# A change to a kernel

A Trainium2 kernel in raw Bass. Each change is traced through the code before it is run; then its result is given, and at the end why.

## The inputs

The reference program's inputs, by name, type and shape:

~~~text
x: float32 [6250, 64]
src: int32 [206250]
dst: int32 [206250]
edge_attr_32: float32 [206250, 32]
L0_gnn_u: float32 [256, 32]
L0_gnn_W1: float32 [96, 64]
L0_gnn_b1: float32 [64]
L0_gnn_W2: float32 [160, 64]
L0_gnn_b2: float32 [64]
L1_gnn_W0: float32 [64, 64]
L1_gnn_b0: float32 [64]
L1_gnn_W1: float32 [64, 64]
L1_gnn_b1: float32 [64]
L1_gnn_W2: float32 [64, 64]
L1_gnn_b2: float32 [64]
L3_gnn_W1: float32 [64, 64]
L3_gnn_b1: float32 [64]
L3_gnn_W2: float32 [64, 64]
L3_gnn_b2: float32 [64]
L3_gnn_W3: float32 [64, 64]
L3_gnn_b3: float32 [64]
~~~

## The kernel

This version passes the check below. Parts that the changes do not touch are left out, as marked.

~~~python
from contextlib import ExitStack
import concourse.bass as bass
from concourse import mybir
P = 128
N = 6250
E = 206250
D = 64
FE = 32
FG = 32
NB = -(-N // P)
NP = NB * P
LAST = N - (NB - 1) * P
GT = 4
UN = 4
T = -(-E // (P * GT * UN)) * GT * UN
NG = T // GT
EP = P * T
PADNODE = 8191
ROW = D + 4
C_SLO, C_DLO, C_SRC, C_DST = D, D + 1, D + 2, D + 3
CAP = P
J = NB + 1
SLOTS = NP * J
OVB = SLOTS
ROWS = SLOTS + EP
BIG = 1.0e6
PARTS = 3
ZW = PARTS * D
# ... lines 29 to 34 stand in the diff
I32 = mybir.dt.int32
ALU = mybir.AluOpType
ACT = mybir.ActivationFunctionType
AX = mybir.AxisListType.X
class Names:
    pass
class Chain:
    def __init__(self, eng, sem, base):
        self.eng, self.sem, self.base, self.n = eng, sem, base, 0
    def __call__(self, ins, apart=False):
        self.n += 1
        ins.then_inc(self.sem, 1)
        (wait_apart if apart else wait)(self.eng, self.sem, self.base + self.n)
def looped(eng, count, unroll, body):
    for n in range(min(unroll, count)):
        body(n, n)
    rounds = count // unroll
    if rounds > 2:
        with eng.Fori(1, rounds) as i:
            for q in range(unroll):
                body(i * unroll + q, q)
    else:
        for n in range(unroll, rounds * unroll):
            body(n, n % unroll)
    for n in range(max(rounds, 1) * unroll, count):
        body(n, n % unroll)
def wait(eng, sem, value):
    if isinstance(value, int) and value <= 0:
        return
    eng.wait_ge(sem, value)
def wait_apart(eng, sem, value):
    if isinstance(value, int):
        return wait(eng, sem, value)
    value = eng.to_reg(value)
    eng.wait_ge(sem, 1)
    eng.wait_ge(sem, value)
def build(nc, t):
    with ExitStack() as ctx:
        k = Names()
        k.inp = t
        def sb(name, shape, dt=F32):
            return ctx.enter_context(nc.sbuf_tensor(name, shape, dt))
        k.sem = lambda name: ctx.enter_context(nc.semaphore(name))
        k.bank = [ctx.enter_context(nc.psum_tensor(f"bank{i}", [P, 512], F32)) for i in range(8)]
        k.rows_d = nc.dram_tensor("rows_d", (ROWS, ROW), F32, kind="Internal").ap()
        k.a_d = nc.dram_tensor("a_d", (NB, P, J * P), BF16, kind="Internal").ap()
        k.at_d = nc.dram_tensor("at_d", (NB, P, J * P), BF16, kind="Internal").ap()
        k.z_d = nc.dram_tensor("z_d", (NP, D), F32, kind="Internal").ap()
# ... lines 83 to 90 stand in the diff
        k.z3b = sb("z3b", [P, NB, PARTS, D], BF16)
        k.deg = sb("deg", [P, NB])
        k.degov = sb("degov", [P, NB])
        k.degp = sb("degp", [P, SG, NB])
        k.dinv1 = sb("dinv1", [P, NB])
        k.dinv3 = sb("dinv3", [P, NB])
        k.dtmp = sb("dtmp", [P, NB])
        k.iota = sb("iota", [P, P])
        k.ident = sb("ident", [P, P])
# ... lines 100 to 104 left out
        k.epsc = sb("epsc", [P, 1])
# ... lines 106 to 115 left out
        k.bias = sb("bias", [P, 8, D])
        k.cat = sb("cat", [P, 2, P])
        k.catT = sb("catT", [P, P])
        k.lin_in = sb("lin_in", [P, 2, D])
        k.linT = sb("linT", [D, P])
        k.aggt = sb("aggt", [P, 2, D])
        k.st6 = sb("st6", [P, 6])
        k.mv = sb("mv", [P, 2])
        k.std = sb("std", [P, 1])
        k.rstd = sb("rstd", [P, 1])
        k.rem = sb("rem", [P, D])
        k.outb = sb("outb", [P, 2, D])
        k.nov = sb("nov", [P, 1], I32)
        k.ovmeta = sb("ovmeta", [1, 2], I32)
        k.ovrow = sb("ovrow", [1, D])
# ... lines 131 to 137 stand in the diff
        k.ab = sb("ab", [P, 2, GT, P], BF16)
        k.abT = sb("abT", [P, 2, GT, P], BF16)
        k.run = sb("run", [P, D], BF16)
        k.intra = sb("intra", [P, 2, GT])
        k.junk = sb("junk", [P, GT * P], BF16)
        k.pick = sb("pick", [P, GT, D])
        k.sel = sb("sel", [P, GT])
        k.rank = sb("rank", [P, GT])
# ... lines 146 to 157 left out
def layer_norm(dve, act_sem, std_sem, count, link, k, src, dst):
    link(dve.bn_stats(k.st6[:, :], src), apart=True)
    dve.bn_aggr(k.mv[:, :], k.st6[:, :]).then_inc(act_sem, 1)
    dve.wait_ge(std_sem, count)
    link(dve.reciprocal(k.rstd[:, :], k.std[:, :]))
    link(dve.tensor_scalar(dst, src, k.mv[:, 0:1], k.rstd[:, 0:1], ALU.subtract, ALU.mult))
    return dve.tensor_scalar(dst, dst, 0.0, None, ALU.max)
def split3(pool, link, z, rem, parts):
    link(pool.tensor_copy(parts[0], z), apart=True)
    link(pool.tensor_tensor(rem, z, parts[0], ALU.subtract), apart=True)
    link(pool.tensor_copy(parts[1], rem), apart=True)
    return pool.tensor_tensor(parts[2], rem, parts[1], ALU.subtract)
def block_of(tile, b):
    return tile[:, bass.ds(b, 1), :].rearrange("p o f -> p (o f)")
def parts_of(tile, b):
    return [tile[:, bass.ds(b, 1), i, :].rearrange("p o f -> p (o f)") for i in range(PARTS)]
def node_rows(dram):
    return dram.rearrange("(b p) f -> p b f", p=P)
def prologue(nc, k):
    words = k.arena[:, :]
# ... lines 178 to 189 left out
    tr, mm, cps = k.bank[0], k.bank[1:3], k.bank[3]
# ... lines 191 to 193 left out
    with nc.Block() as block:
        @block.sync
        def _(sp):
            x = k.inp["x"]
            sp.wait_ge(s["p_zero"], 1)
            sp.dma_start(k.xres[:, 0:NB - 1, :], x[0:(NB - 1) * P].rearrange("(b p) f -> p b f", p=P)
                         ).then_inc(s["p_x"], 16)
            sp.dma_start(k.xres[0:LAST, NB - 1, :], x[(NB - 1) * P:N]).then_inc(s["p_x"], 16)
            sp.dma_start(k.srci, k.inp["src"]).then_inc(s["p_idx"], 16)
            sp.dma_start(k.dsti, k.inp["dst"]).then_inc(s["p_idx"], 16)
            sp.dma_start(k.w1n[:, :], k.inp["L0_gnn_W1"][0:D]).then_inc(s["p_w"], 16)
            for j in range(GT):
                sp.dma_start(k.w1e4[FE * j:FE * (j + 1), j, :], k.inp["L0_gnn_W1"][D:D + FE]).then_inc(s["p_w"], 16)
            sp.dma_start(k.w2na[:, :], k.inp["L0_gnn_W2"][0:P]).then_inc(s["p_w"], 16)
            sp.dma_start(k.w2u[:, :], k.inp["L0_gnn_W2"][P:P + FG]).then_inc(s["p_w"], 16)
            sp.dma_start(k.u0[:, :], k.inp["u0_in"]).then_inc(s["p_w"], 16)
            for i, w in enumerate((k.inp["L1_gnn_W0"], k.inp["L1_gnn_W1"], k.inp["L1_gnn_W2"], k.inp["L3_gnn_W1"], k.inp["L3_gnn_W2"])):
                sp.dma_start(k.wl[:, i, :], w).then_inc(s["p_w"], 16)
            for i, b in enumerate((k.inp["L0_gnn_b1"], k.inp["L0_gnn_b2"], k.inp["L1_gnn_b0"], k.inp["L1_gnn_b1"], k.inp["L1_gnn_b2"],
                                   k.inp["L3_gnn_b1"], k.inp["L3_gnn_b2"], k.inp["L3_gnn_b3"])):
                sp.dma_start(k.bias[:, i, :], b.partition_broadcast(P)).then_inc(s["p_w"], 16)
            sp.dma_start(k.w3[:, :], k.inp["L3_gnn_W3"]).then_inc(s["p_w"], 16)
            sp.wait_ge(s["p_slot"], 2)
# ... lines 217 to 219 left out
            sp.dma_start(node_rows(k.ov_d), k.ovf[:, :, :]).then_inc(s["p_clear"], 16)
            with nc.allow_non_contiguous_dma(reason="one word per node"):
                sp.dma_start(k.degov_d.rearrange("(b p) f -> p (b f)", p=P), k.degov[:, :]).then_inc(s["p_clear"], 16)
            sp.wait_ge(s["p_clear"], 16 * (NB + 2))
        @block.gpsimd
        def _(pool):
# ... lines 226 to 239 left out
            def split(b, q):
                wait_apart(pool, s["p_z"], b + 1)
                sub = Chain(pool, s["p_split"], 4 * b)
                sub(split3(pool, sub, block_of(k.zf, b), k.rem[:, :], parts_of(k.z3a, b)))
            looped(pool, NB, 2, split)
        @block.tensor
        def _(pe):
# ... lines 247 to 250 left out
            def step(b, q):
                wait_apart(pe, s["p_in"], b + 1)
                pe.transpose(tr[0:D, 0:P], k.lin_in[:, q, :], k.ident[:, :]).then_inc(s["p_tr"], 1)
                pe.wait_ge(s["p_trs"], b + 1)
                pe.matmul(mm[q][:, 0:D], k.linT[:, :], k.w1n[:, :], start=True, stop=True
                          ).then_inc(s["p_mm"], 1)
            looped(pe, NB, 2, step)
        @block.scalar
        def _(act):
            act.wait_ge(s["p_slot"], 2)
            def step(b, q):
                act.wait_ge(s["p_ln"], b + 1)
                act.activation(k.std[:, :], k.mv[:, 1:2], ACT.Sqrt, bias=k.epsc[:, :]).then_inc(s["p_std"], 1)
                act.wait_ge(s["p_tr"], b + 1)
                act.copy(k.linT[:, :], tr[0:D, 0:P]).then_inc(s["p_trs"], 1)
            looped(act, NB, 2, step)
        @block.vector
        def _(dve):
            link = Chain(dve, s["p_c"], 0)
            link(dve.memset(k.w1e4[:, :, :], 0.0))
            dve.memset(k.xres[:, NB - 1, :], 0.0).then_inc(s["p_zero"], 1)
            link(dve.memset(k.slotrow, 0.0))
            dve.memset(k.slotrow.rearrange("p (j c) -> p j c", c=ROW)[:, :, C_SLO:C_DLO + 1], -1.0
# ... lines 274 to 279 stand in the diff
            dve.memset(k.ovseen[:, :, :], 0.0)
            dve.memset(k.agg0[:, :, :], 0.0)
            dve.memset(k.degov[:, :], 0.0).then_inc(s["p_slot"], 1)
            dve.wait_ge(s["p_idx"], 32)
            link(dve.memset(k.ab_val[:, 2 * T:], 0.0))
            for c, v in ((0, k.srci), (1, k.dsti)):
                tmp = k.pos0.bitcast(I32)
                link(dve.tensor_copy(metai[:, :, 2 + c], v))
                link(dve.tensor_scalar(tmp, v, 7, None, ALU.logical_shift_right))
                link(dve.tensor_copy(abv[:, 0:T, c], tmp))
                link(dve.tensor_scalar(tmp, v, P - 1, None, ALU.bitwise_and))
                link(dve.tensor_copy(meta[:, :, c], tmp))
            a, b = abv[:, 0:T, 0], abv[:, 0:T, 1]
            link(dve.tensor_tensor(k.cap, a, b, ALU.is_equal))
            link(dve.tensor_scalar(k.cap, k.cap, float(CAPD - CAPO), float(CAPO), ALU.mult, ALU.add))
            link(dve.tensor_scalar(k.hop, a, float(NB), BIG, ALU.is_ge, ALU.mult))
            link(dve.tensor_tensor(k.cap, k.cap, k.hop, ALU.add))
            link(dve.scalar_tensor_tensor(k.pos0, b, float(P * J), k.hop, ALU.mult, ALU.add))
            link(dve.tensor_tensor(k.pos0, k.pos0, a, ALU.add))
            link(dve.tensor_scalar(k.hop, a, -1.0, float(NB - P * J), ALU.mult, ALU.add))
            dve.wait_ge(s["p_w"], 16 * WLOADS)
            dve.tensor_copy(k.u0b[:, :], k.u0[:, 0:1].to_broadcast([FG, P])).then_inc(s["p_u"], 1)
            dve.wait_ge(s["p_c2"], 1)
            link(dve.tensor_tensor(k.c2[:, :], cps[:, 0:D], k.bias[:, 1, :], ALU.add))
            dve.wait_ge(s["p_x"], 32)
            first = link.n
            def norm(b, q):
                sub = Chain(dve, s["p_c"], first + 4 * b)
                ins = layer_norm(dve, s["p_ln"], s["p_std"], b + 1, sub, k, block_of(k.xres, b), block_of(k.h0, b))
                sub(ins, apart=True)
                wait_apart(dve, s["p_tr"], b - 1)
                dve.tensor_copy(k.lin_in[:, q, :], block_of(k.h0, b)).then_inc(s["p_in"], 1)
            def table(b, q):
                dve.wait_ge(s["p_mm"], b + 1)
                dve.tensor_tensor(block_of(k.zf, b), mm[q][:, 0:D], k.bias[:, 0, :], ALU.add
                                  ).then_inc(s["p_z"], 1)
            def step(b, q):
                norm(b, q)
                if not (isinstance(b, int) and b == 0):
                    table(b - 1, 1 - q)
            looped(dve, NB, 2, step)
            table(NB - 1, (NB - 1) % 2)
def bucket_stage(nc, k):
    loaded = [k.sem(f"attr_loaded{q}") for q in range(UN)]
# ... lines 324 to 328 left out
    LINKS, FLINKS = 5, 4
# ... lines 330 to 340 left out
    with nc.Block() as block:
        @block.sync
        def _(sp):
            def load(n, u):
                wait(sp, s["projected"], n - UN + 1)
                sp.dma_start(k.attrT[:, u, :], k.inp["attr_T"][bass.ds(n, 1), :, :].rearrange("o p c -> p (o c)")
                             ).then_inc(loaded[u], 16)
            looped(sp, NG, UN, load)
            for u in range(UN):
                sp.wait_ge(scattered[u], 16 * GT * (NG // UN))
# ... lines 351 to 363 left out
        def _(pe):
            def turn(n, q):
                pe.wait_ge(s["onehot"], n + 1)
                wait(pe, s["onehot_ts"], n)
                for j in range(GT):
                    ins = pe.transpose(turned[:, j, :], k.ab[:, q, j, :], k.identb[:, :])
                ins.then_inc(s["onehot_t"], 1)
# ... lines 371 to 380 left out
            def step(n, u):
                q = u % 2
                pe.wait_ge(s["onehot_ts"], n + 1)
                for j in range(GT):
                    if j != shared - 1:
                        last = max(j + 1, shared) - GT
# ... lines 387 to 398 left out
                for j in range(GT):
                    ins = pe.matmul(counts(q), k.ab[:, q, j, :], k.ab[:, q, j, D:2 * D],
# ... lines 401 to 408 left out
        def _(act):
            def keep(n, q):
                wait(act, s["counted"], n - 1)
                act.wait_ge(s["onehot_t"], n + 1)
                act.copy(k.abT[:, q, :, :], turned).then_inc(s["onehot_ts"], 1)
            def step(n, u):
                q = u % 2
                wait(act, s["over"], n - 1)
                for j in range(GT):
                    if j:
                        act.wait_ge(s["intra"], GT * n + j)
                    act.wait_ge(s["same"], GT * n + max(j + 1, shared))
                    act.activation(k.junk[:, 0:(j + 1) * P], same[j], ACT.Relu, bias=k.minus1[:, :],
                                   accum_out=k.intra[:, q, j:j + 1]).then_inc(s["intra"], 1)
                keep(n + 1, 1 - q)
                act.wait_ge(s["projected"], n + 1)
                wait(act, scattered[u], slot_free(n, u))
                act.copy(k.rowbuf[:, u, :, 0:D], q_ps.rearrange("p (j f) -> p j f", j=GT)).then_inc(s["q_kept"], 1)
# ... lines 427 to 440 left out
                def link(ins):
                    ins.then_inc(s["b_c"], 1)
# ... lines 443 to 498 left out
def edge_buffers(k):
    table = k.z3b[:, :, :, :].rearrange("p b i f -> p (b i f)").bitcast(F32)
    def taker(space):
        at = [0]
        def take(shape, dt):
# ... lines 504 to 506 left out
            words = n if dt == F32 else n // 2
            part = space[:, at[0]:at[0] + words]
# ... lines 509 to 514 left out
    k.strip = take((EU, J, ROW), F32)
# ... lines 516 to 526 left out
def edge_stage(nc, k):
    edge_buffers(k)
    strip = [k.sem(f"strip{q}") for q in range(EU)]
# ... lines 530 to 551 left out
    last = (NB - 1, (NB - 1) % EU, SG - 1)
    with nc.Block() as block:
        @block.sync
        def _(sp):
            def load(b, r):
                src = k.rows_d[bass.ds(b * (P * J), P * J), :] if not isinstance(b, int) else \
                    k.rows_d[b * P * J:(b + 1) * P * J]
                src = src.rearrange("(p j) c -> p j c", p=P)
                for lo, hi in zip(cuts, cuts[1:]):
                    sp.dma_start(k.strip[:, r, lo:hi, :], src[:, lo:hi, :]).then_inc(strip[r], 16)
            def step(b, r, more=True):
                for g in range(SG):
                    t = group(b, r, g)
                    sp.wait_ge(s["a_kept"], t.n + 1)
                    sp.dma_start(k.a_d[bass.ds(b, 1), :, GT * P * g:GT * P * g + t.m * P].rearrange("o p c -> p (o c)"),
                                 k.atile[:, g, 0:t.m, :].rearrange("p j c -> p (j c)")).then_inc(a_out[g], 16)
                    sp.wait_ge(s["at_kept"], t.n + 1)
                    cols = bass.ds(b * P, P)
                    own = t.m if g < SG - 1 else t.m - 1
                    sp.dma_start(k.at_d[GT * g:GT * g + own, :, cols].rearrange("a p c -> p a c"),
                                 k.attile[:, g, 0:own, :]).then_inc(at_out[g], 16)
                    if g == SG - 1:
                        sp.dma_start(k.at_d[bass.ds(b, 1), :, NB * P:J * P].rearrange("o p c -> p (o c)"),
                                     k.attile[:, g, t.m - 1, :]).then_inc(at_out[g], 16)
                if more:
                    sp.wait_ge(s["presum"], SG * b + SG)
                    load(b + EU, r)
# ... lines 579 to 587 left out
        def _(pe):
            def front(t):
                wait_apart(pe, s["lanes"], t.n + 1)
                wait(pe, s["d_t"], t.n)
                for j in range(t.m):
                    ins = pe.transpose(d_t[:, j, :], k.oh[:, t.g, j, 1, :], k.identb[:, :])
                ins.then_inc(s["turned"], 1)
                wait(pe, s["a_kept"], t.n)
                for j in range(t.m):
                    ins = pe.matmul(a_ps[:, j * P:(j + 1) * P], k.oh[:, t.g, j, 0, :], k.oh[:, t.g, j, 1, :],
# ... lines 598 to 600 left out
                for j in range(t.m):
                    ins = pe.matmul(at_ps[:, j * P:(j + 1) * P], k.oh[:, t.g, j, 1, :], k.oh[:, t.g, j, 0, :],
                                    start=True, stop=True)
                ins.then_inc(s["at_sum"], 1)
            def gather(t):
                if t is None:
                    return
                table = parts_of(k.z3a, t.b)
                pe.wait_ge(s["d_t"], t.n + 1)
                wait(pe, s["presum"], t.n - EU + 1)
                for j in range(t.m):
                    out = gat(t.q)[:, j * D:(j + 1) * D]
                    for i in range(PARTS):
                        ins = pe.matmul(out, k.dT[:, t.q, j, :], table[i], start=(i == 0), stop=(i == PARTS - 1))
                ins.then_inc(s["gathered"], 1)
            def total(t):
# ... lines 617 to 621 left out
                for j in range(t.m):
                    ins = pe.matmul(tot(t.q)[:, j, :], k.ohf[:, t.q, j, :], k.msg[:, t.q, j, :], start=True, stop=True)
                ins.then_inc(s["summed"], 1)
            def step(b, r):
                for g in range(SG):
                    front(group(b, r, g))
                    gather(group(b, r, g, 1))
                    total(group(b, r, g, 2))
# ... lines 630 to 634 left out
        def _(act):
# ... lines 636 to 642 left out
            def step(b, r):
                for g in range(SG):
                    t = group(b, r, g)
                    act.wait_ge(s["turned"], t.n + 1)
                    wait(act, s["gathered"], t.n - EU + 1)
                    act.copy(k.dT[:, t.q, 0:t.m, :], d_t[:, 0:t.m, :]).then_inc(s["d_t"], 1)
                    act.wait_ge(s["a_sum"], t.n + 1)
                    wait(act, a_out[g], b * 16)
                    act.copy(k.atile[:, g, 0:t.m, :].rearrange("p j c -> p (j c)"), a_ps[:, 0:t.m * P]
                             ).then_inc(s["a_kept"], 1)
                    act.wait_ge(s["at_sum"], t.n + 1)
                    wait(act, at_out[g], b * (32 if g == SG - 1 else 16))
                    act.activation(k.attile[:, g, 0:t.m, :].rearrange("p j c -> p (j c)"), at_ps[:, 0:t.m * P],
                                   ACT.Copy, accum_out=k.degp[:, g, bass.ds(b, 1)]).then_inc(s["at_kept"], 1)
                    message(group(b, r, g, 1))
# ... lines 658 to 660 left out
        def _(pool):
            def lanes(t):
                pool.wait_ge(s["lanes"], t.n + 1)
                wait(pool, s["summed"], t.n - EU + 1)
                own = k.oh[:, t.g, 0:t.m, 0, :]
                pool.tensor_tensor(k.ohf[:, t.q, 0:t.m, :], own, own, ALU.mult).then_inc(s["lanes_f"], 1)
            def step(b, r):
                for g in range(SG):
                    lanes(group(b, r, g))
            looped(pool, NB, EU, step)
        @block.vector
        def _(dve):
            def lanes(t):
                if t is None:
                    return
                if t.g == 0:
                    dve.wait_ge(strip[t.r], strip_loaded(t.b, t.r))
                wait(dve, s["at_sum"], t.n - SG + 1)
                wait(dve, s["lanes_f"], t.n - SG + 1)
                val = k.strip[:, t.r, GT * t.g:GT * t.g + t.m, C_SLO:C_DLO + 1]
                dve.tensor_tensor(k.oh[:, t.g, 0:t.m, :, :],
                                  k.iota[:, :].unsqueeze(1).unsqueeze(1).to_broadcast([P, t.m, 2, P]),
                                  val.unsqueeze(3).to_broadcast([P, t.m, 2, P]), ALU.is_equal).then_inc(s["lanes"], 1)
            def presum(t):
# ... lines 685 to 687 left out
                wait(dve, s["message"], t.n - EU + 1)
                dve.tensor_tensor(k.presum[:, t.q, 0:t.m, :], gat(t.q)[:, 0:t.m * D].rearrange("p (j f) -> p j f", f=D),
                                  k.strip[:, t.r, GT * t.g:GT * t.g + t.m, 0:D], ALU.add).then_inc(s["presum"], 1)
            def add(t):
# ... lines 692 to 694 left out
                wait(dve, s["added"], t.n)
                if t.g < SG - 1:
                    own = k.agg0[:, GT * t.g:GT * t.g + t.m, :]
                    dve.tensor_tensor(own, tot(t.q)[:, 0:t.m, :], own, ALU.add).then_inc(s["added"], 1)
                else:
                    link = Chain(dve, s["e_c"], t.b)
                    own = k.agg0[:, GT * t.g:GT * t.g + t.m - 1, :]
                    link(dve.tensor_tensor(own, tot(t.q)[:, 0:t.m - 1, :], own, ALU.add))
                    own = block_of(k.agg0, t.b)
                    dve.tensor_tensor(own, tot(t.q)[:, t.m - 1, :], own, ALU.add).then_inc(s["added"], 1)
            def step(b, r):
                for g in range(SG):
                    lanes(group(b, r, g, -1))
                    presum(group(b, r, g, 1))
                    add(group(b, r, g, 3))
            lanes(group(0, 0, 0))
            looped(dve, NB, EU, step)
            presum(group(*last))
            for back in (2, 1, 0):
                add(group(*last, back))
def drained(pool, sem):
    pool.wait_ge(sem, 16)
    pool.dma_reset(range(sem.num, sem.num + 1))
    pool.sem_clear(sem)
def overflow_ends(pool, k, i, sem):
    pool.dma_start(k.ovmeta[:, :], k.rows_d[bass.ds(i + OVB, 1), C_SRC:C_DST + 1].bitcast(I32)).then_inc(sem, 16)
    drained(pool, sem)
    return pool.value_load(k.ovmeta[0:1, 0:1]), pool.value_load(k.ovmeta[0:1, 1:2])
def overflow_sum(pool, k, sem, transposed):
    nov = pool.value_load(k.nov[0:1, 0:1])
    with pool.If(nov > 0):
        pool.dma_start(node_rows(k.z_d), k.zf[:, :, :]).then_inc(sem, 16)
        drained(pool, sem)
        with pool.Fori(0, nov) as i:
            src, dst = overflow_ends(pool, k, i, sem)
            frm, to = (dst, src) if transposed else (src, dst)
            pool.dma_start(k.ov_d[bass.ds(to, 1), :], k.z_d[bass.ds(frm, 1), :], accum_op=ALU.add).then_inc(sem, 16)
            drained(pool, sem)
        overflow_take(pool, k, sem)
# ... lines 734 to 747 stand in the diff
            def link(ins):
                ins.then_inc(step, 1)
                pool.wait_ge(step, 1)
                pool.sem_clear(step)
            nov = pool.value_load(k.nov[0:1, 0:1])
            with pool.If(nov > 0):
                pool.dma_start(node_rows(k.z_d), k.zf[:, :, :]).then_inc(sem, 16)
                drained(pool, sem)
                with pool.Fori(0, nov) as i:
                    src, dst = overflow_ends(pool, k, i, sem)
                    pool.dma_start(k.ovrow[:, :], k.rows_d[bass.ds(i + OVB, 1), 0:D]).then_inc(sem, 16)
                    drained(pool, sem)
                    pool.dma_start(k.ovp[:, :], k.z_d[bass.ds(dst, 1), :]).then_inc(sem, 16)
                    drained(pool, sem)
                    link(pool.tensor_tensor(k.ovmsg[:, :], k.ovrow[:, :], k.ovp[:, :], ALU.add))
                    link(pool.tensor_scalar(k.ovmsg[:, :], k.ovmsg[:, :], 0.0, None, ALU.max))
                    pool.dma_start(k.ov_d[bass.ds(src, 1), :], k.ovmsg[:, :], accum_op=ALU.add).then_inc(sem, 16)
                    drained(pool, sem)
                    pool.dma_start(k.degov_d[bass.ds(dst, 1), :], k.one1[:, :], accum_op=ALU.add).then_inc(sem, 16)
                    drained(pool, sem)
                pool.dma_start(k.ovf[:, :, :], node_rows(k.ov_d)).then_inc(sem, 16)
# ... lines 769 to 773 left out
                pool.dma_start(node_rows(k.ov_d), k.zf[:, :, :]).then_inc(sem, 16)
                drained(pool, sem)
def node_stage(nc, k):
    s = {n: k.sem(n) for n in ("n_cat", "n_tr", "n_trs", "n_mm", "n_ln", "n_std", "n_in", "n_tr2", "n_trs2", "n_mm2",
                               "n_z", "n_split", "n_c", "n_deg", "n_root", "n_root3")}
    tr, tr2, mm, mm2 = k.bank[0], k.bank[1], k.bank[2:4], k.bank[4:6]
    w0 = k.wl[:, 0, :]
    with nc.Block() as block:
        @block.tensor
        def _(pe):
            def first(b, q):
                pe.wait_ge(s["n_cat"], b + 1)
                pe.transpose(tr[:, 0:P], k.cat[:, q, :], k.ident[:, :]).then_inc(s["n_tr"], 1)
# ... lines 787 to 789 left out
            def second(b, q):
                wait_apart(pe, s["n_in"], b + 1)
                pe.transpose(tr2[0:D, 0:P], k.lin_in[:, q, :], k.ident[:, :]).then_inc(s["n_tr2"], 1)
# ... lines 793 to 795 left out
            def step(b, q):
                first(b, q)
                if not (isinstance(b, int) and b == 0):
                    second(b - 1, 1 - q)
# ... lines 800 to 802 left out
        def _(act):
            act.wait_ge(s["n_deg"], 1)
            act.activation(k.dinv1[:, :], k.dtmp[:, :], ACT.Sqrt).then_inc(s["n_root"], 1)
            act.wait_ge(s["n_deg"], 2)
            act.activation(k.dinv3[:, :], k.degp[:, 0, :], ACT.Sqrt).then_inc(s["n_root"], 1)
            def first(b):
                act.wait_ge(s["n_tr"], b + 1)
                act.copy(k.catT[:, :], tr[:, 0:P]).then_inc(s["n_trs"], 1)
            def second(b):
                act.wait_ge(s["n_ln"], b + 1)
                act.activation(k.std[:, :], k.mv[:, 1:2], ACT.Sqrt, bias=k.epsc[:, :]).then_inc(s["n_std"], 1)
                act.wait_ge(s["n_tr2"], b + 1)
                act.copy(k.linT[:, :], tr2[0:D, 0:P]).then_inc(s["n_trs2"], 1)
            def step(b, q):
                first(b)
                if not (isinstance(b, int) and b == 0):
                    second(b - 1)
# ... lines 820 to 822 left out
        def _(dve):
# ... lines 824 to 827 left out
            dve.tensor_scalar(k.degp[:, 0, :], k.deg[:, :], 1.0, None, ALU.add).then_inc(s["n_deg"], 1)
# ... lines 829 to 839 left out
            def update(b, q):
                sub = Chain(dve, s["n_c"], start + 5 * b)
# ... lines 842 to 846 left out
                ins = layer_norm(dve, s["n_ln"], s["n_std"], b + 1, sub, k, x, k.lin_in[:, q, :])
                ins.then_inc(s["n_in"], 1)
            def table(b, q):
                dve.wait_ge(s["n_mm2"], b + 1)
                dve.tensor_scalar(block_of(k.zf, b), mm2[q][:, 0:D], k.dinv1[:, bass.ds(b, 1)], None,
                                  ALU.mult).then_inc(s["n_z"], 1)
            def step(b, u):
                q = u % 2
                gather(b, q)
                if not (isinstance(b, int) and b == 0):
                    update(b - 1, 1 - q)
                if not (isinstance(b, int) and b <= 1):
                    table(b - 2, q)
            looped(dve, NB, 4, step)
            update(NB - 1, (NB - 1) % 2)
            table(NB - 2, (NB - 2) % 2)
            table(NB - 1, (NB - 1) % 2)
        @block.gpsimd
        def _(pool):
            def split(b, q):
                wait_apart(pool, s["n_z"], b + 1)
                sub = Chain(pool, s["n_split"], 4 * b)
                sub(split3(pool, sub, block_of(k.zf, b), k.rem[:, :], parts_of(k.z3b, b)))
            looped(pool, NB, 2, split)
def layers(nc, k):
    gcn1 = dict(matrix="a", dinv=k.dinv1, loop=False)
    gcn3 = dict(matrix="a", dinv=k.dinv3, loop=True)
    plan = [
        dict(gcn1, bias=2, then="linear", w=k.wl[:, 1, :], out_dinv=k.dinv1),
        dict(gcn1, bias=3, then="linear", w=k.wl[:, 2, :], out_dinv=k.dinv1),
        dict(gcn1, bias=4, then="norm"),
        dict(matrix="at", dinv=None, loop=False, bias=None, then="norm linear", w=k.wl[:, 3, :], out_dinv=k.dinv3),
        dict(gcn3, bias=5, then="linear", w=k.wl[:, 4, :], out_dinv=k.dinv3),
# ... lines 880 to 1020 stand in the diff
_INS = ["x", "L0_gnn_W1", "L0_gnn_W2", "L1_gnn_W0", "L1_gnn_W1", "L1_gnn_W2", "L3_gnn_W1", "L3_gnn_W2", "L3_gnn_W3",
        "L0_gnn_b1", "L0_gnn_b2", "L1_gnn_b0", "L1_gnn_b1", "L1_gnn_b2", "L3_gnn_b1", "L3_gnn_b2", "L3_gnn_b3"]
def kernel(**inputs):
    import numpy as np
    import concourse.bacc as bacc
    from concourse.bass_utils import run_bass_kernel_spmd
    arrays = {name: np.ascontiguousarray(inputs[name]) for name in _INS}
    for name in ("src", "dst"):
        padded = np.full((EP,), PADNODE, np.int32)
        padded[:E] = np.asarray(inputs[name])
        arrays[name] = padded.reshape(P, T)
    attrs = np.zeros((EP, FE), np.float32)
# ... lines 1033 to 1035 left out
    arrays["u0_in"] = np.ascontiguousarray(np.asarray(inputs["L0_gnn_u"])[0:1].T)
# ... lines 1037 to 1043 left out
~~~

## The check

Each version is built for the chip and then run in the instruction-level simulator with its race detector on. The run must end, and the outputs must be finite and agree with the reference within bounds. A version can fail by a data race, a semaphore race, a deadlock, NaN or inf, wrong values, a read of memory that it has not written, or a refusal by the build. The simulator fills memory that was never written with NaN and refuses most reads of bytes that still belong to an earlier tile.

## Change 1, to the kernel above

~~~diff
--- before.py
+++ after.py
@@ -29,6 +29,7 @@
 SG = -(-J // GT)
 EU = 2
 NS = 4
+TAIL = 3
 EPS = 1e-5
 F32 = mybir.dt.float32
 BF16 = mybir.dt.bfloat16
@@ -83,8 +84,10 @@
         k.ov_d = nc.dram_tensor("ov_d", (NP, D), F32, kind="Internal").ap()
         k.degov_d = nc.dram_tensor("degov_d", (NP, 1), F32, kind="Internal").ap()
         k.xres = sb("xres", [P, NB, D])
-        k.h0 = sb("h0", [P, NB, D])
-        k.agg0 = sb("agg0", [P, NB, D])
+        k.strip_h = sb("strip_h", [P, J * P], BF16)
+        k.strip_agg = sb("strip_agg", [P, J * P], BF16)
+        k.h0 = k.strip_h[:, :].bitcast(F32)[:, 0:NB * D].rearrange("p (b f) -> p b f", f=D)
+        k.agg0 = k.strip_agg[:, :].bitcast(F32)[:, 0:NB * D].rearrange("p (b f) -> p b f", f=D)
         k.zf = sb("zf", [P, NB, D])
         k.ovf = sb("ovf", [P, NB, D])
         k.z3a = sb("z3a", [P, NB, PARTS, D], BF16)
@@ -131,7 +134,8 @@
         k.ovmsg = sb("ovmsg", [1, D])
         k.ovp = sb("ovp", [1, D])
         k.one1 = sb("one1", [1, 1])
-        words = max(12 * T + 64, EU * J * ROW + 2 * SG * GT * P, NS * J * P // 2)
+        k.zeros = sb("zeros", [P, D])
+        words = max(12 * T + 64, EU * J * ROW + 2 * SG * GT * P, (2 * NS - 2) * J * P // 2)
         k.arena = sb("arena", [P, words])
         k.rowbuf = sb("rowbuf", [P, UN, GT, ROW])
         k.attrT = sb("attrT", [P, UN, P])
@@ -274,6 +278,7 @@
                        ).then_inc(s["p_slot"], 1)
             dve.memset(k.ovf[:, :, :], 0.0)
             dve.memset(k.epsc[:, :], EPS)
+            dve.memset(k.zeros[:, :], 0.0)
             dve.memset(k.minus1[:, :], -1.0)
             dve.memset(k.run[:, :], 0.0)
             dve.memset(k.ones4[:, :], 1.0)
@@ -734,14 +739,10 @@
 def overflow_take(pool, k, sem):
     pool.dma_start(k.ovf[:, :, :], node_rows(k.ov_d)).then_inc(sem, 16)
     drained(pool, sem)
-    pool.memset(k.h0[:, :, :], 0.0).then_inc(k.s_ovz, 1)
-    pool.wait_ge(k.s_ovz, 1)
-    pool.sem_clear(k.s_ovz)
-    pool.dma_start(node_rows(k.ov_d), k.h0[:, :, :]).then_inc(sem, 16)
+    pool.dma_start(node_rows(k.ov_d), k.zeros[:, :].unsqueeze(1).to_broadcast([P, NB, D])).then_inc(sem, 16)
     drained(pool, sem)
 def first_overflow(nc, k):
     sem, step = k.sem("ov_dma"), k.sem("ov_step")
-    k.s_ovz = k.sem("ov_zero")
     with nc.Block() as block:
         @block.gpsimd
         def _(pool):
@@ -880,141 +881,181 @@
         dict(gcn3, bias=6, then="linear", w=k.w3[:, :], out_dinv=k.dinv3),
         dict(gcn3, bias=7, then="out"),
     ]
-    s = {n: k.sem("l_" + n) for n in ("ov", "sum", "ready", "tr", "trs", "mm", "z", "split", "ln", "std", "ovdma")}
-    strip, out = [k.sem(f"l_strip{q}") for q in range(NS)], [k.sem(f"l_out{q}") for q in range(2)]
-    linear = norms = 0
+    linear = norms = resident_loads = 0
     for n, spec in enumerate(plan):
-        layer(nc, k, s, strip, out, n, spec, linear * NB, norms * NB)
-        linear += "linear" in spec["then"]
-        norms += "norm" in spec["then"]
-def layer(nc, k, s, strip, out, n, spec, lin0, ln0):
-    strips = k.arena[:, 0:NS * J * P // 2].bitcast(BF16).rearrange("p (s j c) -> p s j c", s=NS, j=J)
-    matrix = k.a_d if spec["matrix"] == "a" else k.at_d
-    z3, z3n = (k.z3b, k.z3a) if n % 2 == 0 else (k.z3a, k.z3b)
-    n0 = n * NB
-    has_linear, has_norm, is_out = "linear" in spec["then"], "norm" in spec["then"], spec["then"] == "out"
-    chain, splits = k.sem(f"l_c{n}"), k.sem(f"l_k{n}")
-    acc, tr, mm = k.bank[0:2], k.bank[2], k.bank[3:5]
-    def slot_base(q):
-        return 16 * n * len(range(q, NB, NS))
+        spec["n"], spec["n0"], spec["lin0"], spec["ln0"] = n, n * NB, linear * NB, norms * NB
+        spec["has_linear"], spec["has_norm"], spec["is_out"] = (x in spec["then"] for x in ("linear", "norm", "out"))
+        spec["fresh"] = n == 0 or spec["matrix"] != plan[n - 1]["matrix"]
+        resident_loads += spec["fresh"]
+        spec["resident_loads"] = resident_loads
+        linear += spec["has_linear"]
+        norms += spec["has_norm"]
+    s = {n: k.sem("l_" + n) for n in ("ov", "sum", "ready", "tr", "trs", "mm", "z", "ln", "std", "ovdma")}
+    loaded, out = [k.sem(f"l_strip{q}") for q in range(NS)], [k.sem(f"l_out{q}") for q in range(2)]
+    kept = [k.sem(f"l_kept{b}") for b in range(NS)]
+    chain, splits = [k.sem(f"l_c{n}") for n in range(len(plan))], [k.sem(f"l_k{n}") for n in range(len(plan))]
+    arena = k.arena[:, 0:(2 * NS - 2) * J * P // 2].bitcast(BF16).rearrange("p (s j) -> p s j", s=2 * NS - 2)
+    stream = [arena[:, q, :] for q in range(NS)]
+    stay = [arena[:, NS, :], arena[:, NS + 1, :], k.strip_h[:, :], k.strip_agg[:, :]]
+    acc, tr, mm = k.bank[0:4] + k.bank[7:8], k.bank[4], k.bank[5:7]
+    def acc_of(b, u):
+        return acc[4 if isinstance(b, int) and b == NB - 1 else u][:, 0:ZW]
+    def streamed(q):
+        return len(range(NS + q, NB, NS))
     with nc.Block() as block:
         @block.sync
         def _(sp):
-            def load(b, q):
-                sp.dma_start(strips[:, q, :, :].rearrange("p j c -> p (j c)"),
-                             matrix[bass.ds(b, 1), :, :].rearrange("o p c -> p (o c)")).then_inc(strip[q], 16)
-            def step(b, q):
-                sp.wait_ge(s["sum"], n0 + b + 1)
-                load(b + NS, q)
-            for b in range(NS):
-                load(b, b)
-            looped(sp, NB - NS, NS, step)
+            for spec in plan:
+                n0 = spec["n0"]
+                matrix = k.a_d if spec["matrix"] == "a" else k.at_d
+                def load(b, to, sem):
+                    sp.dma_start(to, matrix[bass.ds(b, 1), :, :].rearrange("o p c -> p (o c)")).then_inc(sem, 16)
+                if spec["fresh"]:
+                    for b in range(NS):
+                        wait(sp, s["sum"], n0 - NB + b + 1)
+                        load(b, stay[b], kept[b])
+                for q in range(NS):
+                    last = NS + q + NS * (streamed(q) - 1)
+                    wait(sp, s["sum"], n0 - NB + last + 1)
+                    load(NS + q, stream[q], loaded[q])
+                def step(b, q):
+                    sp.wait_ge(s["sum"], n0 + b + NS + 1)
+                    load(b + 2 * NS, stream[q], loaded[q])
+                looped(sp, NB - 2 * NS, NS, step)
         @block.tensor
         def _(pe):
-            def half(b, u, lo, hi):
-                for a in range(lo, hi):
-                    rhs = z3[:, a, :, :] if a < NB else z3[:, bass.ds(b, 1), :, :].rearrange("p o i f -> p (o i) f")
-                    ins = pe.matmul(acc[u % 2][:, 0:ZW], strips[:, u, a, :], rhs.rearrange("p i f -> p (i f)"),
-                                    start=(a == 0), stop=(a == J - 1))
-                return ins
-            def turn(b, q):
-                wait_apart(pe, s["ready"], n0 + b + 1)
-                pe.transpose(tr[0:D, 0:P], k.lin_in[:, q, :], k.ident[:, :]).then_inc(s["tr"], 1)
-            def linear(b, q):
-                pe.wait_ge(s["trs"], lin0 + b + 1)
-                pe.matmul(mm[q][:, 0:D], k.linT[:, :], spec["w"], start=True, stop=True).then_inc(s["mm"], 1)
-            def step(b, u):
-                pe.wait_ge(strip[u], slot_base(u) + (16 * (b // NS) + 16 if isinstance(b, int)
-                                                       else (b - u) * (16 // NS) + 16))
-                wait(pe, s["ready"], n0 + b - 1 if not (isinstance(b, int) and b < 2) else 0)
-                prev = has_linear and not (isinstance(b, int) and b == 0)
-                half(b, u, 0, J // 2)
-                if prev:
+            for spec in plan:
+                n, n0, lin0 = spec["n"], spec["n0"], spec["lin0"]
+                z3 = k.z3b if n % 2 == 0 else k.z3a
+                def part(b, u, lo, hi):
+                    strip = stay[b] if isinstance(b, int) and b < NS else stream[u]
+                    for a in range(lo, hi):
+                        rhs = z3[:, a, :, :] if a < NB else z3[:, bass.ds(b, 1), :, :].rearrange("p o i f -> p (o i) f")
+                        ins = pe.matmul(acc_of(b, u), strip[:, a * P:(a + 1) * P], rhs.rearrange("p i f -> p (i f)"),
+                                        start=(a == 0), stop=(a == J - 1))
+                    return ins
+                def turn(b, q):
+                    if spec["has_linear"]:
+                        wait_apart(pe, s["ready"], n0 + b + 1)
+                        pe.transpose(tr[0:D, 0:P], k.lin_in[:, q, :], k.ident[:, :]).then_inc(s["tr"], 1)
+                def linear(b, q):
+                    if spec["has_linear"]:
+                        pe.wait_ge(s["trs"], lin0 + b + 1)
+                        pe.matmul(mm[q][:, 0:D], k.linT[:, :], spec["w"], start=True, stop=True).then_inc(s["mm"], 1)
+                def strip_there(b, u):
+                    if isinstance(b, int) and b < NS:
+                        pe.wait_ge(kept[b], 16 * spec["resident_loads"])
+                    else:
+                        pe.wait_ge(loaded[u], 16 * n * streamed(u) + (16 * (b // NS) if isinstance(b, int)
+                                                                      else (b - u) * (16 // NS)))
+                def step(b, u):
+                    if isinstance(b, int) and b < 2:
+                        return
+                    strip_there(b, u)
+                    if not (isinstance(b, int) and b < NS):
+                        pe.wait_ge(s["ready"], n0 + b - NS + 1)
+                    if isinstance(b, int) and b == 2:
+                        part(b, u, 0, J // 4)
+                        turn(0, 0)
+                        part(b, u, J // 4, J // 2)
+                        linear(0, 0)
+                    else:
+                        part(b, u, 0, J // 2)
                     turn(b - 1, (u - 1) % 2)
-                half(b, u, J // 2, J).then_inc(s["sum"], 1)
-                if prev:
+                    part(b, u, J // 2, J).then_inc(s["sum"], 1)
                     linear(b - 1, (u - 1) % 2)
-            looped(pe, NB, NS, step)
-            if has_linear:
+                wait(pe, splits[n - 1], 4 * (NB - TAIL) if n else 0)
+                for b in (0, 1):
+                    strip_there(b, b)
+                    part(b, b, 0, NB - TAIL)
+                wait(pe, splits[n - 1], 4 * NB if n else 0)
+                for b in (0, 1):
+                    part(b, b, NB - TAIL, J).then_inc(s["sum"], 1)
+                looped(pe, NB, NS, step)
                 turn(NB - 1, (NB - 1) % 2)
                 linear(NB - 1, (NB - 1) % 2)
         @block.scalar
         def _(act):
-            def root(b):
-                act.wait_ge(s["ln"], ln0 + b + 1)
-                act.activation(k.std[:, :], k.mv[:, 1:2], ACT.Sqrt, bias=k.epsc[:, :]).then_inc(s["std"], 1)
-            def keep(b):
-                act.wait_ge(s["tr"], lin0 + b + 1)
-                act.copy(k.linT[:, :], tr[0:D, 0:P]).then_inc(s["trs"], 1)
-            def step(b, q):
-                if has_norm:
-                    root(b)
-                if has_linear:
-                    keep(b)
-            def store(b, q, rows):
-                act.wait_ge(s["ready"], n0 + b + 1)
-                act.dma_start(k.inp["out"][bass.ds(b * P, rows), :], k.outb[0:rows, q, :]).then_inc(out[q], 16)
-            if is_out:
-                looped(act, NB - 1, 2, lambda b, q: store(b, q, P))
-                store(NB - 1, (NB - 1) % 2, LAST)
-                for q in range(2):
-                    act.wait_ge(out[q], 16 * len(range(q, NB, 2)))
-            elif has_norm or has_linear:
-                looped(act, NB, 2, step)
+            for spec in plan:
+                n0, lin0, ln0 = spec["n0"], spec["lin0"], spec["ln0"]
+                def step(b, q):
+                    if spec["has_norm"]:
+                        act.wait_ge(s["ln"], ln0 + b + 1)
+                        act.activation(k.std[:, :], k.mv[:, 1:2], ACT.Sqrt, bias=k.epsc[:, :]).then_inc(s["std"], 1)
+                    if spec["has_linear"]:
+                        act.wait_ge(s["tr"], lin0 + b + 1)
+                        act.copy(k.linT[:, :], tr[0:D, 0:P]).then_inc(s["trs"], 1)
+                def store(b, q, rows):
+                    act.wait_ge(s["ready"], n0 + b + 1)
+                    act.dma_start(k.inp["out"][bass.ds(b * P, rows), :], k.outb[0:rows, q, :]).then_inc(out[q], 16)
+                if spec["is_out"]:
+                    looped(act, NB - 1, 2, lambda b, q: store(b, q, P))
+                    store(NB - 1, (NB - 1) % 2, LAST)
+                    for q in range(2):
+                        act.wait_ge(out[q], 16 * len(range(q, NB, 2)))
+                else:
+                    looped(act, NB, 2, step)
         @block.vector
         def _(dve):
-            LINKS = 2 + spec["loop"] + (spec["dinv"] is not None) + 4 * has_norm
-            def epilogue(b, q):
-                link = Chain(dve, chain, b * LINKS)
-                own = bass.ds(b, 1)
-                x, agg = block_of(k.xres, b), k.aggt[:, q, :]
-                dve.wait_ge(s["sum"], n0 + b + 1)
-                link(dve.tensor_reduce(agg, acc[q][:, 0:ZW].rearrange("p (i f) -> p f i", i=PARTS), AX, ALU.add))
-                if isinstance(b, int) and b == 0:
-                    dve.wait_ge(s["ov"], n + 1)
-                link(dve.tensor_tensor(agg, agg, block_of(k.ovf, b), ALU.add))
-                if spec["loop"]:
-                    link(dve.tensor_tensor(agg, agg, block_of(k.zf, b), ALU.add))
-                if spec["dinv"] is not None:
-                    link(dve.scalar_tensor_tensor(agg, agg, spec["dinv"][:, own], k.bias[:, spec["bias"], :],
-                                                  ALU.mult, ALU.add))
-                if is_out:
-                    wait(dve, out[q], 16 * (b // 2) if isinstance(b, int) else (b - q) * 8)
-                    dve.tensor_tensor(k.outb[:, q, :], agg, x, ALU.add).then_inc(s["ready"], 1)
-                elif not has_norm:
-                    dve.tensor_scalar(k.lin_in[:, q, :], agg, 0.0, None, ALU.max).then_inc(s["ready"], 1)
-                else:
+            for spec in plan:
+                n, n0, lin0, ln0 = spec["n"], spec["n0"], spec["lin0"], spec["ln0"]
+                links = 2 + spec["loop"] + (spec["dinv"] is not None) + 4 * spec["has_norm"]
+                def epilogue(b, u):
+                    q = u % 2
+                    link = Chain(dve, chain[n], b * links)
+                    own = bass.ds(b, 1)
+                    x, agg = block_of(k.xres, b), k.aggt[:, q, :]
+                    dve.wait_ge(s["sum"], n0 + b + 1)
+                    link(dve.tensor_reduce(agg, acc_of(b, u).rearrange("p (i f) -> p f i", i=PARTS), AX, ALU.add))
+                    if isinstance(b, int) and b == 0:
+                        dve.wait_ge(s["ov"], n + 1)
+                    link(dve.tensor_tensor(agg, agg, block_of(k.ovf, b), ALU.add))
+                    if spec["loop"]:
+                        link(dve.tensor_tensor(agg, agg, block_of(k.zf, b), ALU.add))
                     if spec["dinv"] is not None:
-                        link(dve.scalar_tensor_tensor(x, agg, 0.0, x, ALU.max, ALU.add), apart=True)
+                        link(dve.scalar_tensor_tensor(agg, agg, spec["dinv"][:, own], k.bias[:, spec["bias"], :],
+                                                      ALU.mult, ALU.add))
+                    if spec["is_out"]:
+                        wait(dve, out[q], 16 * (b // 2) if isinstance(b, int) else (b - q) * 8)
+                        dve.tensor_tensor(k.outb[:, q, :], agg, x, ALU.add).then_inc(s["ready"], 1)
+                    elif not spec["has_norm"]:
+                        dve.tensor_scalar(k.lin_in[:, q, :], agg, 0.0, None, ALU.max).then_inc(s["ready"], 1)
                     else:
-                        link(dve.tensor_tensor(x, agg, x, ALU.add), apart=True)
-                    dst = k.lin_in[:, q, :] if has_linear else block_of(k.zf, b)
-                    layer_norm(dve, s["ln"], s["std"], ln0 + b + 1, link, k, x, dst).then_inc(s["ready"], 1)
-                assert link.n == LINKS, (link.n, LINKS)
-            def table(b, q):
-                dve.wait_ge(s["mm"], lin0 + b + 1)
-                dve.tensor_scalar(block_of(k.zf, b), mm[q][:, 0:D], spec["out_dinv"][:, bass.ds(b, 1)], None,
-                                  ALU.mult).then_inc(s["z"], 1)
-            def step(b, q):
-                epilogue(b, q)
-                if has_linear and not (isinstance(b, int) and b == 0):
-                    table(b - 1, 1 - q)
-            looped(dve, NB, 2, step)
-            if has_linear:
+                        if spec["dinv"] is not None:
+                            link(dve.scalar_tensor_tensor(x, agg, 0.0, x, ALU.max, ALU.add), apart=True)
+                        else:
+                            link(dve.tensor_tensor(x, agg, x, ALU.add), apart=True)
+                        dst = k.lin_in[:, q, :] if spec["has_linear"] else block_of(k.zf, b)
+                        layer_norm(dve, s["ln"], s["std"], ln0 + b + 1, link, k, x, dst).then_inc(s["ready"], 1)
+                    assert link.n == links, (link.n, links)
+                def table(b, q):
+                    if spec["has_linear"]:
+                        dve.wait_ge(s["mm"], lin0 + b + 1)
+                        dve.tensor_scalar(block_of(k.zf, b), mm[q][:, 0:D], spec["out_dinv"][:, bass.ds(b, 1)], None,
+                                          ALU.mult).then_inc(s["z"], 1)
+                def step(b, u):
+                    epilogue(b, u)
+                    if isinstance(b, int) and b == 2:
+                        table(0, 0)
+                    if not (isinstance(b, int) and b < 2):
+                        table(b - 1, (u - 1) % 2)
+                looped(dve, NB, NS, step)
                 table(NB - 1, (NB - 1) % 2)
         @block.gpsimd
         def _(pool):
-            overflow_sum(pool, k, s["ovdma"], spec["matrix"] == "at")
-            pool.sem_inc(s["ov"], 1)
-            def split(b, q):
-                if has_linear:
-                    wait_apart(pool, s["z"], lin0 + b + 1)
-                else:
-                    wait_apart(pool, s["ready"], n0 + b + 1)
-                sub = Chain(pool, splits, 4 * b)
-                sub(split3(pool, sub, block_of(k.zf, b), k.rem[:, :], parts_of(z3n, b)))
-            if not is_out:
-                looped(pool, NB, 2, split)
+            for spec in plan:
+                n, z3n = spec["n"], k.z3a if spec["n"] % 2 == 0 else k.z3b
+                overflow_sum(pool, k, s["ovdma"], spec["matrix"] == "at")
+                pool.sem_inc(s["ov"], 1)
+                def split(b, q):
+                    if spec["has_linear"]:
+                        wait_apart(pool, s["z"], spec["lin0"] + b + 1)
+                    else:
+                        wait_apart(pool, s["ready"], spec["n0"] + b + 1)
+                    sub = Chain(pool, splits[n], 4 * b)
+                    sub(split3(pool, sub, block_of(k.zf, b), k.rem[:, :], parts_of(z3n, b)))
+                if not spec["is_out"]:
+                    looped(pool, NB, 2, split)
 CAPO = CAP
 CAPD = 2 * CAP
 WLOADS = 1 + GT + 3 + 5 + 8 + 1
~~~

### Trace

1. The diff, in order.
 - `TAIL = 3` is added.
 - `h0` and `agg0` become F32 views of two BF16 tiles, `strip_h` and `strip_agg`, `[P, J*P]`.
 - `zeros` `[P, D]` is added, and the arena formula uses `2*NS-2` strips.
 - The prologue gains a memset of `zeros`.
 - `overflow_take` writes `ov_d` from a broadcast of `zeros`; the memset of `h0` and `s_ovz` go.
 - `layers` puts all layers in one Block. It has four resident strips `stay` (sems `kept`) and four streamed ones (sems `loaded`), accumulators in banks 0-3 and 7, `tr` in bank 4 and `mm` in banks 5-6. PE, ACT, DVE and Pool bodies are rewritten, with `splits[n-1]` carrying the order between layers.

2. Constants: NB = 49, J = 50, SG = 13, T = 1616, ROW = 68. Arena words: 12T+64 = 19456; 6800+13312 = 20112; six strips 6*3200 = 19200. The maximum stays 20112. A strip tile holds 12800 B against 12544 B for the old `h0`, so growth is 2*256+256 = 768 B. The total cannot be formed from the printed lines. `[:, 0:NB*D]` takes 3136 of 3200 words, in bounds.

3. Who writes `zeros`? The prologue's DVE memset does, and its reader is Pool in a later Block. The DMA source has a step of 0, and the Trainium skill's DMA page allows a source to repeat. Its destination names each element once. Closed by the Block boundary and `drained`.

4. Does any layer still read `h0` or `agg0` after strips land on them? `overflow_take` no longer names `h0`, and the printed layer lines name neither. The earlier stages are separate Blocks. Closed.

5. Strip loads. `streamed(q)` is 12, 11, 11, 11. In layer n, slot 0 first waits `sum >= n0-49+48+1 = n0`, so every block of the previous layer has been summed. In the layer, `sum >= n0+b+5` precedes loading b+8: b=0 waits for block 4 and loads 8; b=40 waits for 44 and loads 48. PE waits `16*n*streamed(u)` plus 16 at b=4, and 192 at b=48 on slot 0, which is the twelfth load. Symbolic b=20, u=0 gives 80, the fifth load. These agree. Resident reloads at n=3 and n=4 wait for the previous layer's block b; `resident_loads` runs 1,1,1,2,3,3,3, which matches `kept`.

6. Across layers on PE. Blocks 0 and 1 begin after `4*(NB-TAIL)` = 184 on `splits[n-1]`, so z3 blocks 0..45 are written. They use banks 0 and 1, last read by `epilogue(44)` and `epilogue(45)`. The split of 45 follows `table(45)`, which follows `epilogue(46)`, or in the norm-only layer `ready` of 45. Either covers both reads. The tail waits 196, and columns 46..49 follow. Block 48 goes to bank 7, so bank 0 is free for the early start. Banks 2, 3 and 7 are next written after 196. Closed.

7. Banks inside a layer: `pe.wait_ge(s["ready"], n0 + b - NS + 1)`. b=4 waits for `epilogue(0)`, b=48 for `epilogue(44)`. DVE uses the same `acc_of(b, u)`, and both `looped` calls unroll by 4, so 48 is an int on both sides.

8. Can the start deadlock in the norm-linear layer? DVE `epilogue(1)` needs ACT's second root, behind ACT's copy of `tr` for block 0. PE issues `turn(0)` inside step 2, which needs only `ready` of block 0. Then `linear(0)`, `turn(1)`, `sum` of 2 and `linear(1)` follow. DVE step 2 can proceed. No cycle.

9. `lin_in` and `linT`. `epilogue(2)` overwrites `lin_in[0]` after `sum` of block 2, issued after `turn(0)`. The Trainium skill's tensor-engine page states matmuls start and complete in program order, so the transpose has finished. `linT` is rewritten for block b after `tr`, which follows `linear(b-1)` on PE. Both hold.

10. `mm[q]`, two banks. Question: before `linear(b)` writes `mm[b%2]`, has `table(b-2)` read it? In a middle trip, b=20: PE step 21 runs `turn(20)` after `ready >= n0+21`, set by `epilogue(20)`. DVE's order is `epilogue(19)`, `table(18)`, `epilogue(20)`, so the read is covered. At the end, b=48: `turn(48)` waits for `epilogue(48)`, which follows `table(46)`. Covered.

11. The first trip, b=2. DVE steps 0 and 1 run no table. Step 2 runs `epilogue(b, u)`, then `if isinstance(b, int) and b == 2: table(0, 0)`, then `table(1, 1)`. So `table(0)` comes after `epilogue(2)`'s increment of `ready`. PE step 3 runs half of block 3, `turn(2)` behind `ready >= n0+3`, the other half, then `linear(2, 0)`, writing `mm[0]`, bank 5. Its only own wait is `trs >= lin0+3`, ACT's copy of block 2. That copy waits on `tr`, and in the norm layer on `ln` of block 2, both set without `table(0)`.

12. Does another wait close it? PE waits on `kept[3]`, filled by SP, which depends on `sum` from the previous layer. PE never waits on `z`; `splits[n-1]` belongs to the previous layer. From the DVE side, `table(0)` waits `mm >= lin0+1`, set by `linear(0)`. Thus `table(0)`'s read of bank 5 and `linear(2)`'s write of it have no order. `linear(3)` into `mm[1]` is safe: `turn(3)` needs `epilogue(3)`, after both tables.

13. Layer 0 has a linear, so this arises at once. By time, about 25 matmuls of block 3 usually separate the two accesses, so values would probably be right. Yet no semaphore makes it so, and the PSUM page warns that a PE write and a DVE read of one bank are not arbitrated.

14. Pool: `zf` for overflow and splits is protected because DVE's block 0 waits `ov >= n+1`, incremented after the earlier splits. The z3 halves alternate, and each split follows a `sum` of its own layer. No further fault appears.

15. Forecast: strips, accumulators and layer hand-offs are ordered; the moved `table(0)` leaves `mm[0]` open to `linear(2)` on every schedule's ordering graph. The race detector should report this PSUM pair first, in layer 0.

Verdict before the run: it fails with a data race (chance of passing: 13 in 100).

### Result

The version failed with a data race.

~~~text
PsumBankConflict: PSUM bank conflict (core 0): PE WRITE(bank5) and the earlier DVE READ(bank5) both use PSUM bank 5, partitions 0-31, and nothing orders them: the earlier instruction is DVE instruction #8910 and engine PE is only synchronized with DVE instructions through #8909.
Prior Instruction I-12256 : DVE TensorScalarPtr wait:S[l_mm]>=1 out=[dt.float32@zf_set:[[3136, 128], [1, 64]]] in=[dt.float32@bank5_set:[[512, 128], [1, 64]], dt.float32@dinv1_set:[[49, 128], [1, 1]]] op0=AluOpType.mult reverse0=False op1=AluOpType.bypass reverse1=False apply_transpose=False is_tensor_scalar_addr=False is_scalar_tensor_tensor=False is_tensor_tensor_scan=False negate_second_output=False  update:S[l_z]++1
Current Instruction I-8377 :  PE Matmult wait:S[l_trs]>=3 out=[dt.float32@bank5_set:[[512, 128], [1, 64]]] in=[dt.float32@wl_set+64:[[320, 64], [1, 64]], dt.float32@linT_set:[[128, 64], [1, 128]]] start_tensor_calc=True stop_tensor_calc=True tile_size=(64, 128) tile_position=(0, 0)  update:S[l_mm]++1
~~~

## Trying a fix

Steps 11 to 13 found this fault: DVE #8910, waiting `l_mm` >= 1, is `table(0)`; PE's matmul waiting `l_trs` >= 3 is `linear(2)`; #8909 is then the increment of `epilogue(2)`. The repair must place `table(0)` before that increment, restoring the steady order.

~~~diff
--- before.py
+++ after.py
@@ -1035,7 +1035,7 @@
                                           ALU.mult).then_inc(s["z"], 1)
                 def step(b, u):
-                    epilogue(b, u)
                     if isinstance(b, int) and b == 2:
                         table(0, 0)
+                    epilogue(b, u)
                     if not (isinstance(b, int) and b < 2):
                         table(b - 1, (u - 1) % 2)
~~~

`turn(2)` waits for `epilogue(2)`, which now follows `table(0)`, so `linear(2)` is ordered behind the read of bank 5. The new risk is a deadlock, but `linear(0)` needs only `epilogue(0)`, ACT's first copy and strips, all available before `epilogue(2)`. No count or space changes. `table(1)` still precedes `epilogue(3)`. A fault in a later layer that the first stop hid remains possible, though the printed waits show none. Chance of passing: 84 in 100.

The patched version passed the check.

In the simulator the run confirms the swap; the patched version was not run on a chip. The patch cures the fault and keeps the rest of the change. It gives up the placing of block 2's `ready` increment ahead of `table(0)`. "The repair must place `table(0)` before that increment" is too strict: a wait of PE for `z` of at least `lin0 + 1` before `linear(2)` would order the read as well (not run).

## Why change 1 failed

The rule that decides the case comes from the message: a PE write and a DVE read of one PSUM bank need an order. The Trainium skill's PSUM page adds that the hardware does not arbitrate the two in one bank and quadrant. The first kernel ran `table(0)` in step 1, ahead of `epilogue(2)`, so the `ready` wait in `turn(2)`, ahead of `linear(2)` on PE, covered the read.

On a chip an overlap of the two would be a bank collision, but half of block 3, 25 matmuls, stands on PE between `turn(2)` and `linear(2)`, so whether they would overlap there is unclear (not run).

The trace in hindsight. The trace's forecast was right, in the kind of fault and in the PSUM pair. Step 11 decided it by placing the read after the increment, step 12 by finding no other wait that covers it.

The separation in step 13, "values would probably be right", is an estimate of timing that no run shows. Step 3 leans on the Block boundary without a printed line for what it does. That the patched version passes supports the closures of steps 5 to 10 and 14 in the simulator. The trace named no second fault, and none showed.

To carry over. When a change moves a consumer to a later step, as here in the first trips of a software pipeline, check that the engine of the next writer of that PSUM bank still waits, directly or through another engine, for an increment made by the last read or by a later compute instruction of the reading engine.
